# A change to a kernel

A Trainium2 kernel in raw Bass. Each change is traced through the code before it is run; then its result is given, and at the end why.

## The inputs

From the reference program:

~~~python
kernel_name = 'mk_decoder_postln_d1_seqx_r8_1de5f0'
~~~

The reference program's inputs, by name, type and shape:

~~~text
x: float32 [4, 512, 128]
ctx_1024: float32 [4, 77, 128]
L0_attn_Wq: float32 [16, 128, 64]
L0_attn_Wk: float32 [16, 128, 64]
L0_attn_Wv: float32 [16, 128, 64]
L0_attn_bq: float32 [16, 64]
L0_attn_bk: float32 [16, 64]
L0_attn_bv: float32 [16, 64]
L0_attn_Wo: float32 [1024, 128]
L0_attn_bo: float32 [128]
L0_xattn_Wq: float32 [128, 128]
L0_xattn_Wk: float32 [128, 128]
L0_xattn_Wv: float32 [128, 128]
L0_xattn_Wo: float32 [128, 128]
L0_ffn_kernel: bfloat16 [128, 128]
L0_ffn_input_scale: float32 [1]
L0_ffn_kernel_scale: float32 [1]
L0_ffn_bias: bfloat16 [128]
~~~

## The kernel

This version passes the check below. Parts that the changes do not touch are left out, as marked.

~~~python
import numpy as np
import concourse.bass as bass
from concourse import mybir
from contextlib import ExitStack
B, S, E = 4, 512, 128
H, D = 16, 64
T = 128
NT = S // T
PAIRS = H // 2
UNITS = PAIRS * B
HALF = [slice(0, D), slice(D, 2 * D)]
def self_attention(nc, banks, attn_t, xT, w_qkv, b_qk, causal, ident_f, later, later_in):
    f32, f32r, bf16 = mybir.dt.float32, mybir.dt.float32r, mybir.dt.bfloat16
    ALU, ACT, AX = mybir.AluOpType, mybir.ActivationFunctionType, mybir.AxisListType
    ctx = ExitStack()
    with ctx:
        sb = lambda name, shape, dt=f32: ctx.enter_context(nc.sbuf_tensor(name, shape, dt))
        sem = lambda name: ctx.enter_context(nc.semaphore(name))
        x_t = sb("x_t", [128, B * S])
        x_hi = sb("x_hi", [128, B * S], f32r)
        x_lo = sb("x_lo", [128, B * S], f32r)
        w_all = sb("w_all", [128, PAIRS, 3, 2 * D])
        w_hi = sb("w_hi", [128, PAIRS, 2, 2 * D], f32r)
        w_lo = sb("w_lo", [128, PAIRS, 2, 2 * D], f32r)
        bias_qk = sb("bias_qk", [128, 2, PAIRS])
        neg_mask = sb("neg_mask", [128, S])
        unused = sb("unused", [128, 2, NT, S], bf16)
        ident_r = sb("ident_r", [128, 128])
        ones64 = sb("ones64", [128, D])
        ones_r = sb("ones_r", [128, 128], f32r)
        q_hi, q_lo, k_hi, k_lo = (sb(n, [128, 2, S], f32r) for n in ("q_hi", "q_lo", "k_hi", "k_lo"))
        v_nat = sb("v_nat", [128, 4, NT, 2 * D])
        neg_max = sb("neg_max", [128, 2, NT, 128])
        shift = sb("shift", [128, 2, S], f32r)
        probs = sb("probs", [128, 2, 2560])
        p_sum = sb("p_sum", [128, 2, 2, S - T])
        ln_sum = sb("ln_sum", [128, S])
        r_near = sb("r_near", [128, S])
        r_neg = sb("r_neg", [128, S])
        st = banks[:, 0:2, :]
        mx = banks[:, 2:4, :]
        aux = [banks[:, 4, :], banks[:, 5, :]]
        o_ps = banks[:, 6, :]
        su = banks[:, 7, :]
        x_in = [sem(f"x_in{b}") for b in range(B)]
        w_in, w_rest_in, const_in = sem("w_in"), sem("w_rest_in"), sem("const_in")
        x_hi_out, x_lo_out, w_hi_out, w_lo_out, filled = (
            sem("x_hi_out"), sem("x_lo_out"), sem("w_hi_out"), sem("w_lo_out"), sem("filled"))
        q_done, k_done, v_done, rows_done = sem("q_done"), sem("k_done"), sem("v_done"), sem("rows_done")
        max_done, st_done, o_done, sum_done = sem("max_done"), sem("st_done"), sem("o_done"), sem("sum_done")
        qh_out, kh_out, v_out, rows_out, exp_out = (
            sem("qh_out"), sem("kh_out"), sem("v_out"), sem("rows_out"), sem("exp_out"))
        ln_out, near_out = sem("ln_out"), sem("near_out")
        ql_out, kl_out, max_out, err_out, neg_out, o_out = (
            sem("ql_out"), sem("kl_out"), sem("max_out"), sem("err_out"), sem("neg_out"), sem("o_out"))
        masked, added, summed = sem("masked"), sem("added"), sem("summed")
        CONSTS = 16 * 3
        AT, STEP = (0, 1024, 1792, 1792 + 256), (512, 384, 384, 384)
        GROUPS = (((0, 0),), ((1, 0),), ((2, 0), (3, 256)))
        FILLS = (((3, 0),), ((2, 0),), ((1, 0), (0, 256)))
        def has(v):
            return 0 <= v < UNITS
        def place(v):
            return v // PAIRS, v % PAIRS
        def p_of(v, j, h, lo, hi):
            at = AT[j] + h * STEP[j]
            return probs[:, v % 2, at + lo:at + hi]
        block = ctx.enter_context(nc.Block())
        @block.tensor
        def _(pe):
            mm = nc.tensor.matmul
            def maxima(v, k):
                if k == 0:
                    pe.wait_ge(qh_out, v + 1)
                    pe.wait_ge(kh_out, v + 1)
                if v or k:
                    pe.wait_ge(max_out, 3 * v + k)
                for i, at in FILLS[k]:
                    n = (i + 1) * T
                    for h in (0, 1):
                        last = mm(mx[:, h, at:at + n], q_hi[HALF[h], v % 2, i * T:(i + 1) * T], k_hi[HALF[h], v % 2, 0:n],
                                  start=True, stop=True)
                last.then_inc(max_done, 1)
            def scores(v, g):
                par = v % 2
                if g == 0:
                    pe.wait_ge(ql_out, v + 1)
                    pe.wait_ge(kl_out, v + 1)
                if v or g:
                    pe.wait_ge(exp_out, 3 * v + g)
                for j, at in GROUPS[g]:
                    ks, n = slice(j * T, (j + 1) * T), S - j * T
                    for c, (k, q) in enumerate(((k_hi, q_hi), (k_hi, q_lo), (k_lo, q_hi))):
                        for h in (0, 1):
                            mm(st[:, h, at:at + n], k[HALF[h], par, ks], q[HALF[h], par, j * T:S],
                               start=(c == 0), stop=False)
                    if g == 0:
                        pe.wait_ge(rows_out, v + 1)
                    for h in (0, 1):
                        last = mm(st[:, h, at:at + n], ones_r[HALF[h], :], shift[HALF[h], par, j * T:S],
                                  start=False, stop=True)
                last.then_inc(st_done, 1)
            def rows(v):
                pe.wait_ge(max_out, 3 * v + 3)
                if v >= 2:
                    pe.wait_ge(neg_out, v - 1)
                for i in range(NT):
                    last = nc.tensor.transpose(su[:, i * T:(i + 1) * T], neg_max[:, v % 2, i, :], ident_r[:, :])
                last.then_inc(rows_done, 1)
            def sums(v):
                pe.wait_ge(summed, v + 1)
                if v + 1 >= UNITS:
                    pe.wait_ge(neg_out, v)
                for h in (0, 1):
                    mm(su[HALF[h], 0:T], ones64[:, :], p_of(v, 0, h, 0, T), start=True, stop=True)
                for h in (0, 1):
                    last = mm(su[HALF[h], T:S], ones64[:, :], p_sum[:, v % 2, h, :], start=True, stop=True)
                last.then_inc(sum_done, 1)
            def weigh(v, blocks):
                if blocks[0] == 0:
                    pe.wait_ge(masked, 3 * v + 3)
                    pe.wait_ge(v_out, v + 1)
                    if v:
                        pe.wait_ge(o_out, v)
                for j in blocks:
                    for h in (0, 1):
                        last = mm(o_ps[HALF[h], j * T:S], v_nat[:, v % 4, j, HALF[h]], p_of(v, j, h, 0, S - j * T),
                                  start=(j == 0), stop=(j == NT - 1))
                if blocks[-1] == NT - 1:
                    last.then_inc(o_done, 1)
            def values(v):
                b, p = place(v)
                if v:
                    pe.wait_ge(kl_out, v)
                elif v == 0:
                    pe.wait_ge(x_in[0], 16)
                if p == 0 and b:
                    pe.wait_ge(x_in[b], 16)
                for i in range(NT):
                    last = mm(aux[1][:, i * T:(i + 1) * T], x_t[:, b * S + i * T:b * S + (i + 1) * T],
                              w_all[:, p, 2, :], start=True, stop=True)
                last.then_inc(v_done, 1)
            def project(v):
                b, p = place(v)
                xs = slice(b * S, (b + 1) * S)
                if b == 0:
                    pe.wait_ge(w_lo_out, p + 1)
                if p == 0:
                    pe.wait_ge(x_lo_out, b + 1)
                if v:
                    pe.wait_ge(ql_out, v)
                for w, done in ((0, q_done), (1, k_done)):
                    if w == 1:
                        pe.wait_ge(v_out, v + 1)
                    mm(aux[w], w_hi[:, p, w, :], x_hi[:, xs], start=True, stop=False)
                    mm(aux[w], w_hi[:, p, w, :], x_lo[:, xs], start=False, stop=False)
                    mm(aux[w], w_lo[:, p, w, :], x_hi[:, xs], start=False, stop=True).then_inc(done, 1)
            def slot(u):
                if has(u):
                    scores(u, 0)
                if has(u + 1):
                    maxima(u + 1, 0)
                if has(u - 1):
                    sums(u - 1)
                if has(u):
                    scores(u, 1)
                if has(u - 1):
                    weigh(u - 1, (0,))
                if has(u + 1):
                    maxima(u + 1, 1)
                if has(u):
                    scores(u, 2)
                if has(u - 1):
                    weigh(u - 1, (1,))
                if has(u + 2):
                    values(u + 2)
                if has(u + 1):
                    maxima(u + 1, 2)
                if has(u - 1):
                    weigh(u - 1, (2, 3))
                if has(u + 2):
                    project(u + 2)
                if has(u + 1):
                    rows(u + 1)
            pe.wait_ge(w_in, 16)
            pe.wait_ge(const_in, CONSTS)
            pe.wait_ge(filled, 1)
            for u in range(-2, UNITS + 1):
                if u == -1:
                    pe.wait_ge(w_rest_in, 16)
                slot(u)
        @block.scalar
        def _(act):
            act.preload_act_table_set("natural_log_exp_and_others")
            def split_x(b):
                act.wait_ge(x_in[b], 16)
                nc.scalar.copy(x_hi[:, b * S:(b + 1) * S], x_t[:, b * S:(b + 1) * S]).then_inc(x_hi_out, 1)
            def exponentials(v, g):
                act.wait_ge(st_done, 3 * v + g + 1)
                j, n = GROUPS[g][0][0], STEP[g]
                nc.scalar.activation(probs[:, v % 2, AT[j]:AT[j] + 2 * n].rearrange("p (h s) -> p h s", h=2),
                                     st[:, :, 0:n], ACT.Exp, scale=D ** -0.5).then_inc(exp_out, 1)
            def slot(u):
                if has(u):
                    act.wait_ge(rows_done, u + 1)
                    nc.scalar.copy(shift[:, u % 2, :], su).then_inc(rows_out, 1)
                    exponentials(u, 0)
                if has(u - 1):
                    act.wait_ge(sum_done, u)
                    nc.scalar.activation(ln_sum[:, :], su, ACT.Ln).then_inc(ln_out, 1)
                if has(u):
                    exponentials(u, 1)
                if has(u - 1):
                    act.wait_ge(ln_out, u)
                    if u >= 2:
                        act.wait_ge(neg_out, u - 1)
                    nc.scalar.activation(r_near[:, :], ln_sum[:, :], ACT.Exp, scale=-1.0).then_inc(near_out, 1)
                if has(u):
                    exponentials(u, 2)
                if has(u + 2):
                    v = u + 2
                    p = place(v)[1]
                    act.wait_ge(v_done, v + 1)
                    nc.scalar.copy(v_nat[:, v % 4, :, :].rearrange("p i d -> p (i d)"), aux[1]).then_inc(v_out, 1)
                    for w, (done, dst, out) in enumerate(((q_done, q_hi, qh_out), (k_done, k_hi, kh_out))):
                        act.wait_ge(done, v + 1)
                        nc.scalar.activation(dst[:, v % 2, :], aux[w], ACT.Identity,
                                             bias=bias_qk[:, w, p:p + 1]).then_inc(out, 1)
            split_x(0)
            act.wait_ge(const_in, CONSTS)
            for u in range(-2, UNITS + 1):
                slot(u)
                if u % PAIRS == 2 and u // PAIRS + 1 < B:
                    split_x(u // PAIRS + 1)
        @block.vector
        def _(dve):
            V = nc.vector
            def split_x(b):
                dve.wait_ge(x_hi_out, b + 1)
                xs = slice(b * S, (b + 1) * S)
                V.tensor_tensor(x_lo[:, xs], x_t[:, xs], x_hi[:, xs].bitcast(f32), ALU.subtract).then_inc(x_lo_out, 1)
            def maxima(v, k):
                if k == 0 and v >= 2:
                    dve.wait_ge(rows_done, v - 1)
                dve.wait_ge(max_done, 3 * v + k + 1)
                for i, at in FILLS[k]:
                    n = (i + 1) * T
                    for h in (0, 1):
                        last = V.tensor_tensor_reduce(
                            out=unused[:, h, i, 0:n], in0=mx[:, h, at:at + n], in1=neg_mask[:, S - n:S], scale=-1.0,
                            scalar=3.0e38, op0=ALU.add, op1=ALU.min, accum_out=neg_max[:, v % 2, i, h * D:h * D + 1])
                last.then_inc(max_out, 1)
            def low_halves(v):
                p = place(v)[1]
                for w, ready, hi, lo, out in ((0, qh_out, q_hi, q_lo, ql_out), (1, kh_out, k_hi, k_lo, kl_out)):
                    dve.wait_ge(ready, v + 1)
                    V.scalar_tensor_tensor(
                        out=lo[:, v % 2, :], in0=aux[w], scalar=bias_qk[:, w, p:p + 1],
                        in1=hi[:, v % 2, :].bitcast(f32), op0=ALU.add, op1=ALU.subtract).then_inc(out, 1)
            def slot(u):
                if has(u + 1):
                    low_halves(u + 1)
                    maxima(u + 1, 0)
                    maxima(u + 1, 1)
                if has(u - 1):
                    dve.wait_ge(near_out, u)
                    V.tensor_tensor(su, su, r_near[:, :], ALU.mult).then_inc(err_out, 1)
                if has(u + 1):
                    maxima(u + 1, 2)
                if has(u - 1):
                    b, p = place(u - 1)
                    dve.wait_ge(err_out, u)
                    if u >= 2:
                        dve.wait_ge(o_out, u - 1)
                    V.scalar_tensor_tensor(out=r_neg[:, :], in0=su, scalar=2.0, in1=r_near[:, :],
                                           op0=ALU.subtract, op1=ALU.mult).then_inc(neg_out, 1)
                    dve.wait_ge(neg_out, u)
                    dve.wait_ge(o_done, u)
                    V.scalar_tensor_tensor(out=attn_t[:, p, b * S:(b + 1) * S], in0=o_ps, scalar=-1.0,
                                           in1=r_neg[:, :], op0=ALU.mult, op1=ALU.mult).then_inc(o_out, 1)
            split_x(0)
            dve.wait_ge(const_in, CONSTS)
            dve.wait_ge(filled, 1)
            for u in range(-1, UNITS + 1):
                slot(u)
                if u % PAIRS == 2 and u // PAIRS + 1 < B:
                    split_x(u // PAIRS + 1)
        @block.gpsimd
        def _(pool):
            def split_w(p):
                if p == 0:
                    pool.wait_ge(w_in, 16)
                elif p == 1:
                    pool.wait_ge(w_rest_in, 16)
                qk = w_all[:, p, 0:2, :]
                nc.gpsimd.tensor_copy(w_hi[:, p, :, :], qk).then_inc(w_hi_out, 1)
                pool.wait_ge(w_hi_out, p + 1)
                nc.gpsimd.tensor_tensor(w_lo[:, p, :, :], qk, w_hi[:, p, :, :].bitcast(f32),
                                        ALU.subtract).then_inc(w_lo_out, 1)
            def causal(blk, pattern):
                return nc.gpsimd.affine_select(out=blk, in_=blk, compare_op=ALU.is_ge, fill=0.0, base=0,
                                               pattern=pattern + [[1, T]], channel_multiplier=-1)
            def slot(u):
                if u + 3 < PAIRS:
                    split_w(u + 3)
                if not has(u):
                    return
                p, acc = probs[:, u % 2, :], p_sum[:, u % 2, :, :]
                heads = lambda j, lo, hi: p[:, AT[j]:AT[j] + 2 * STEP[j]].rearrange(
                    "p (h s) -> p h s", h=2)[:, :, lo:hi] if j < 3 else p[:, AT[2]:AT[2] + 2 * STEP[2]].rearrange(
                    "p (h s) -> p h s", h=2)[:, :, 256 + lo:256 + hi]
                for j in (0, 1):
                    pool.wait_ge(exp_out, 3 * u + j + 1)
                    causal(heads(j, 0, T), [[0, 2]]).then_inc(masked, 1)
                pool.wait_ge(masked, 3 * u + 2)
                if u >= 2:
                    pool.wait_ge(sum_done, u - 1)
                nc.gpsimd.tensor_tensor(acc[:, :, :], heads(0, T, S), heads(1, 0, S - T), ALU.add).then_inc(added, 1)
                pool.wait_ge(exp_out, 3 * u + 3)
                for j in (2, 3):
                    last = causal(heads(j, 0, T), [[0, 2]])
                last.then_inc(masked, 1)
                pool.wait_ge(masked, 3 * u + 3)
                pool.wait_ge(added, 2 * u + 1)
                nc.gpsimd.tensor_tensor(acc[:, :, T:], acc[:, :, T:], heads(2, 0, 2 * T), ALU.add).then_inc(added, 1)
                pool.wait_ge(added, 2 * u + 2)
                nc.gpsimd.tensor_tensor(acc[:, :, 2 * T:], acc[:, :, 2 * T:], heads(3, 0, T), ALU.add).then_inc(summed, 1)
            split_w(0)
            nc.gpsimd.memset(ones64[:, :], 1.0)
            nc.gpsimd.memset(ones_r[:, :].bitcast(f32), 1.0)
            nc.gpsimd.memset(neg_max[:, :, :, :], 0.0).then_inc(filled, 1)
            for u in range(-2, UNITS):
                slot(u)
        @block.sync
        def _(sp):
            sp.dma_start(w_all[:, 0, :, :], w_qkv[:, 0, :, :]).then_inc(w_in, 16)
            for b in range(B):
                sp.dma_start(x_t[:, b * S:(b + 1) * S], xT[:, b * S:(b + 1) * S]).then_inc(x_in[b], 16)
                if b == 0:
                    sp.dma_start(bias_qk[:, :, :], b_qk).then_inc(const_in, 16)
                    sp.dma_start(neg_mask[:, :], causal).then_inc(const_in, 16)
                    sp.dma_start(ident_r[:, :], ident_f).then_inc(const_in, 16)
                    sp.dma_start(w_all[:, 1:, :, :], w_qkv[:, 1:, :, :]).then_inc(w_rest_in, 16)
            for dst, src in later:
                sp.dma_start(dst, src).then_inc(later_in, 16)
HX, DK = 16, 8
C = 77
F = 128
EPS = 1e-5
def rest_of_layer(nc, banks, attn_t, consts, consts_in, x_nat, out):
    wo_s, bo_s, bv_s, ctx_s, wx_s, hmask, gmask, id_f, id_b, fk_s, sc_s, fb_s = consts
    f32, bf16, i32 = mybir.dt.float32, mybir.dt.bfloat16, mybir.dt.int32
    ALU, ACT, AX = mybir.AluOpType, mybir.ActivationFunctionType, mybir.AxisListType
    ctx = ExitStack()
    with ctx:
        sb = lambda name, shape, dt=f32: ctx.enter_context(nc.sbuf_tensor(name, shape, dt))
        sem = lambda name: ctx.enter_context(nc.semaphore(name))
        two = lambda name, shape, dt=f32: [sb(f"{name}{j}", shape, dt) for j in range(2)]
# ... lines 359 to 377 left out
        q2_t = two("q2_t", [128, S])
        mx = two("mx", [128, HX])
        ex = two("ex", [128, HX, C])
        p_t = sb("p_t", [C, 2, HX, T])
# ... lines 382 to 387 left out
        y_b = two("y_b", [128, S], bf16)
        scores = banks[:, 4:8, 0:4 * C].rearrange("p b (h k) -> p b h k", h=4)
        own = [banks[:, 2, :], banks[:, 3, :]]
        wo_ps = [banks[:, 4, :], banks[:, 5, :]]
        tp = [banks[:, 0, :], banks[:, 1, :]]
        tpb = [banks[:, j, 0:S // 2].bitcast(bf16) for j in range(2)]
        PER = 2 * (3 + 1 + 3 + 1 + 8 + 4)
        TWO_PER_TILE, ACT_PARTS = 2 * 2 * NT, 3 * 2 * NT
        (x_nat_in, kv_done, kv_out, heads_out, wo_done, wo_out, y_done, var_out, rstd_out, norm_out, xt_done,
         xt_out, q2_done, q2_out, sc_done, sc_out, max2_out, exp2_out, pt_done, pt_act_out, pt_dve_out, pv_done, o2_out,
         y2_done, quant_out, xqt_done, xqt_out, y3_done, y3_out, link_done, passed2, ffn_k_out, halves_out) = (
            sem(n + "_x") for n in ("""x_nat_in kv_done kv_out heads_out wo_done wo_out y_done var_out rstd_out
            norm_out xt_done xt_out q2_done q2_out sc_done sc_out max2_out exp2_out pt_done pt_act_out pt_dve_out pv_done
            o2_out y2_done quant_out xqt_done xqt_out y3_done y3_out link_done passed2 ffn_k_out halves_out""").split())
        stored = sem("stored")
        LOADS = 16 * len(consts)
        block = ctx.enter_context(nc.Block())
        @block.sync
        def _(sp):
            sp.dma_start(x_s[:, :, :, :], x_nat).then_inc(x_nat_in, 16)
            with sp.Fori(0, B // 2) as it:
                for j in (0, 1):
                    n = it * 2 + j
                    sp.wait_ge(norm_out, it * 6 + (4 + j + 1))
                    sp.dma_start(out[n, :, :, :], y_out[:, bass.ds(n, 1), :, :].rearrange("p o i e -> p (o i) e")
                                 ).then_inc(stored, 16)
            sp.wait_ge(stored, 16 * B)
        @block.tensor
        def _(pe):
            mm = nc.tensor.matmul
            pe.wait_ge(consts_in, LOADS)
            mm(own[0][:, 0:B * C], wx_s[:, 1, :], ctx_s[:, :, :].rearrange("p b k -> p (b k)"),
               start=True, stop=True).then_inc(kv_done, 1)
            for b in range(B):
                last = mm(own[1][0:C, b * E:(b + 1) * E], ctx_s[:, b, :], wx_s[:, 2, :], start=True, stop=True)
            last.then_inc(kv_done, 1)
            for p in range(PAIRS):
                last = mm(tp[0][:, 0:1], wo_s[:, p, :], bv_s[:, p:p + 1], start=(p == 0), stop=(p == PAIRS - 1))
            last.then_inc(kv_done, 1)
            pe.wait_ge(kv_out, 2)
            def four(dst, lhs, rhs, done, transpose=False):
                for i in range(NT):
                    sl = slice(i * T, (i + 1) * T)
                    if transpose:
                        last = nc.tensor.transpose(dst[:, sl], lhs(i), rhs)
                    else:
                        last = mm(dst[:, sl], lhs(i), rhs, start=True, stop=True)
                last.then_inc(done, 1)
            J = (0, 1)
            def project(it):
                for j in J:
                    for p in range(PAIRS):
                        last = mm(wo_ps[j], wo_s[:, p, :], attn_t[:, p, (it * 2 + j) * S:(it * 2 + j + 1) * S],
                                  start=(p == 0), stop=(p == PAIRS - 1))
                    last.then_inc(wo_done, 1)
            def round(it):
                n = lambda j: it * 2 + (j + 1)
                for j in J:
                    pe.wait_ge(wo_out, n(j))
                    four(own[j], lambda i: y_t[j][:, i * T:(i + 1) * T], id_f[:, :], y_done, True)
                for j in J:
                    pe.wait_ge(norm_out, it * 6 + (j + 1))
                    four(own[j], lambda i: xn[j][:, i, :], id_f[:, :], xt_done, True)
                for j in J:
                    pe.wait_ge(xt_out, n(j))
                    mm(own[j], wx_s[:, 0, :], r_s[j][:, :, :].rearrange("p i e -> p (i e)"),
                       start=True, stop=True).then_inc(q2_done, 1)
                pe.wait_ge(q2_out, n(1))
                pe.wait_ge(heads_out, n(1))
                def score(t):
                    j, i = divmod(t, NT)
                    for g in (0, 1):
                        if t > 0:
                            pe.wait_ge(sc_out, it * TWO_PER_TILE + (2 * t + g - 1))
                        for c in (2 * g, 2 * g + 1):
                            last = mm(banks[:, 4 + c, 0:4 * C], q2_t[j][:, i * T:(i + 1) * T],
                                      k_heads[j][:, 4 * c:4 * c + 4, :].rearrange("p h k -> p (h k)"),
                                      start=True, stop=True)
                        last.then_inc(sc_done, 1)
                def transposes(t, f):
                    for h in range(4):
                        last = nc.tensor.transpose(tp[f % 2][0:C, h * T:(h + 1) * T], ex[t % 2][:, 4 * f + h, :],
                                                   id_f[:, :])
                    last.then_inc(pt_done, 1)
                def weigh(t, part):
                    j, i = divmod(t, NT)
                    for a in range(4):
                        for g in range(4):
                            last = mm(own[part][32 * g:32 * g + 32, i * T:(i + 1) * T],
                                      (gm_c[:, a, :], v_heads[j][:, g, a, :])[part], p_t[:, t % 2, 4 * g + a, :],
                                      start=(a == 0), stop=(a == 3))
                    return last
                score(0)
                for t in range(2 * NT + 1):
                    if t + 1 < 2 * NT:
                        score(t + 1)
                    for part in (0, 1):
                        if t < 2 * NT:
                            if part == 0:
                                pe.wait_ge(exp2_out, it * (2 * NT) + (t + 1))
                            if part == 1 or t > 0:
                                pe.wait_ge(pt_act_out, it * ACT_PARTS + (3 * t - 1 + 2 * part))
                            transposes(t, 2 * part)
                            if part == 1:
# ... lines 492 to 522 left out
        def _(act):
            copy = nc.scalar.copy
            act.wait_ge(kv_done, 1)
            copy(k2_s[:, :, :].rearrange("p b k -> p (b k)"), own[0][:, 0:B * C]).then_inc(kv_out, 1)
            act.wait_ge(kv_done, 2)
            copy(v2_s[:, :, :].rearrange("p b e -> p (b e)"), own[1][0:C, :]).then_inc(kv_out, 1)
            act.wait_ge(consts_in, LOADS)
            act.wait_ge(kv_done, 3)
            nc.scalar.activation(bias_y[:, :], tp[0][:, 0:1], ACT.Identity, bias=bo_s[:, 0:1]).then_inc(kv_out, 1)
            act.wait_ge(kv_out, 3)
            with act.Fori(0, B // 2) as it:
                J = (0, 1)
                n = lambda j: it * 2 + (j + 1)
                for j in J:
                    act.wait_ge(wo_done, n(j))
                    nc.scalar.activation(y_t[j][:, :], wo_ps[j], ACT.Identity, bias=bias_y[:, 0:1]).then_inc(wo_out, 1)
                for j in J:
                    act.wait_ge(xt_done, n(j))
                    copy(r_s[j][:, :, :].rearrange("p i e -> p (i e)"), own[j]).then_inc(xt_out, 1)
                for j in J:
                    act.wait_ge(q2_done, n(j))
                    copy(q2_t[j][:, :], own[j]).then_inc(q2_out, 1)
                for t in range(2 * NT):
                    act.wait_ge(sc_out, it * TWO_PER_TILE + (2 * t + 2))
                    nc.scalar.activation(ex[t % 2][:, :, :], ex[t % 2][:, :, :], ACT.Exp,
                                         scale=DK ** -0.5).then_inc(exp2_out, 1)
                    for f in (0, 2, 3):
                        act.wait_ge(pt_done, it * (8 * NT) + (4 * t + f + 1))
                        copy(p_t[:, t % 2, 4 * f:4 * f + 4, :],
                             tp[f % 2][0:C, :].rearrange("p (h s) -> p h s", h=4)).then_inc(pt_act_out, 1)
                for j in J:
                    act.wait_ge(xqt_done, n(j))
                    copy(xq_t[j][:, :], tpb[j]).then_inc(xqt_out, 1)
                for j in J:
                    act.wait_ge(y3_done, n(j))
                    act.wait_ge(ffn_k_out, 1)
                    nc.scalar.activation(y_b[j][:, :], own[j], ACT.Copy, scale=sc_p[:, 0:1]).then_inc(y3_out, 1)
        @block.gpsimd
        def _(pool):
            nc.gpsimd.memset(halves[:, :], -0.5).then_inc(halves_out, 1)
            pool.wait_ge(halves_out, 1)
            with pool.Fori(0, B // 2) as it:
                for l in range(3):
                    for j in (0, 1):
                        c = it * 6 + (2 * l + j + 1)
                        pool.wait_ge(var_out, c)
                        nc.gpsimd.tensor_tensor(rstd[j][:, :], var_e[j][:, :], halves[:, :], ALU.pow).then_inc(rstd_out, 1)
        @block.vector
        def _(dve):
            V = nc.vector
            made = [0, None]
            def link(ins):
                made[0] += 1
                ins.then_inc(link_done, 1)
                dve.wait_ge(link_done, made[0] if made[1] is None else made[1] + made[0])
                dve.sem_inc(passed2, 1)
            def chain(steps, batches=(0, 1)):
                before = [None] * 2
                for step in steps:
                    for j in batches:
                        if before[j] is not None:
                            dve.wait_ge(link_done, before[j] if made[1] is None else made[1] + before[j])
                            dve.sem_inc(passed2, 1)
                        step(j).then_inc(link_done, 1)
                        made[0] += 1
                        before[j] = made[0]
            def rounding(src, scale_r, v, m):
                return (
                    lambda j: V.tensor_scalar(v(j), src(j), scale_r, None, ALU.mult),
                    lambda j: V.tensor_single_scalar(m(j).bitcast(i32), v(j).bitcast(i32), 0x7F800000, ALU.bitwise_and),
                    lambda j: V.tensor_scalar(m(j), m(j), 2.0 ** -6, 1.5 * 2 ** 20, ALU.max, ALU.mult),
                    lambda j: V.tensor_tensor(v(j), v(j), m(j), ALU.add),
                    lambda j: V.tensor_tensor(v(j), v(j), m(j), ALU.subtract),
                    lambda j: V.tensor_tensor(m(j), v(j), v(j), ALU.mult),
                    lambda j: V.tensor_scalar(m(j), m(j), 448.0 ** 2, 3.0e38, ALU.is_gt, ALU.mult),
                    lambda j: V.tensor_scalar(m(j), m(j), 3.0e38, 0.0, ALU.mult, ALU.mult))
            def bn(j):
                for i in range(NT):
                    last = V.bn_stats(out=stats[j][:, i, :], in_=r_s[j][:, i, :])
                return last
            def aggregate(j):
                for i in range(NT):
                    last = V.bn_aggr(out=mv[j][:, i, :], in_=stats[j][:, i, :])
                return last
            def layernorm(*residual):
                chain(residual + (bn, aggregate))
                for j in (0, 1):
                    dve.wait_ge(link_done, made[1] + made[0] - 1 + j)
                    dve.sem_inc(passed2, 1)
                    V.tensor_scalar(var_e[j][:, :], mv[j][:, :, 1], EPS, None, ALU.add).then_inc(var_out, 1)
            dve.wait_ge(consts_in, LOADS)
            V.tensor_copy(gm_c[:, :, :], gmask[0:C, :, :])
# ... lines 615 to 617 left out
            dve.wait_ge(link_done, made[0])
            V.tensor_tensor(fkq[:, :], qv[0][:, 0:F], qm[0][:, 0:F], ALU.add).then_inc(ffn_k_out, 1)
            dve.wait_ge(kv_out, 2)
            dve.wait_ge(x_nat_in, 16)
            base = made[0]
            with dve.Fori(0, B // 2) as it:
                made[0] = base
                made[1] = it * PER
                J = (0, 1)
# ... lines 627 to 638 left out
                def add_heads(j):
                    dve.wait_ge(y_done, n(j))
                    return V.tensor_tensor(flat(r_s[j]), own[j],
                                           x_s[:, bass.ds(it * 2 + j, 1), :, :].rearrange("p o i e -> p (o i e)"), ALU.add)
# ... lines 643 to 650 left out
                def evacuate(t):
                    dve.wait_ge(pt_done, it * (8 * NT) + (4 * t + 2))
                    V.tensor_copy(p_t[:, t % 2, 4:8, :],
                                  tp[1][0:C, :].rearrange("p (h s) -> p h s", h=4)).then_inc(pt_dve_out, 1)
                def normalise(j):
                    dve.wait_ge(pv_done, it * (2 * NT) + NT * (j + 1))
                    link(V.reciprocal(rs2[j][:, :], own[0]))
                    V.tensor_tensor(y_t[j][:, :], own[1], rs2[j][:, :], ALU.mult).then_inc(o2_out, 1)
                for t in range(2 * NT):
# ... lines 660 to 665 left out
                    for g in (0, 1):
# ... lines 667 to 670 left out
                        V.tensor_tensor(ex[t % 2][:, 8 * g:8 * g + 8, :].rearrange("p (b h) k -> p b h k", b=2),
                                        scores[:, 2 * g:2 * g + 2, :, :],
                                        half(mx[t % 2], g).unsqueeze(3).broadcast_to([128, 2, 4, C]),
                                        ALU.subtract).then_inc(sc_out, 1)
                    if t == NT + 1:
                        normalise(0)
                evacuate(2 * NT - 1)
                normalise(1)
                def add_context(j):
                    dve.wait_ge(y2_done, n(j))
                    return V.tensor_tensor(flat(r_s[j]), own[j], flat(xn[j]), ALU.add)
                def add_bias(j):
                    dve.wait_ge(y3_out, n(j))
                    return V.tensor_tensor(xq[j][:, :].rearrange("p (i e) -> p i e", i=NT),
                                           y_b[j][:, :].rearrange("p (i e) -> p i e", i=NT),
                                           fb_s[:, :].unsqueeze(1).broadcast_to([128, NT, F]), ALU.add)
                def add_ffn(j):
                    return V.tensor_tensor(flat(r_s[j]), xq[j][:, :], flat(xn[j]), ALU.add)
                for l in (1, 2):
                    if l == 2:
                        chain((lambda j: V.tensor_copy(x_b[j][:, :], flat(xn[j])),)
                              + rounding(lambda j: x_b[j][:, :], sc_r[:, 0:1], lambda j: qv[j][:, :], lambda j: qm[j][:, :]))
                        for j in J:
                            dve.wait_ge(link_done, made[1] + made[0] - 1 + j)
                            dve.sem_inc(passed2, 1)
                            V.tensor_tensor(xq[j][:, :], qv[j][:, :], qm[j][:, :], ALU.add).then_inc(quant_out, 1)
                        layernorm(add_bias, add_ffn)
                    else:
# ... lines 699 to 708 left out
_INS = ["xT", "w_qkv", "b_qk", "b_v", "causal", "ident", "x_nat", "wo", "b_o", "ctx_t", "w_x", "head_mask",
        "group_mask", "ident_f", "ffn_k", "scales", "ffn_b"]
def program(nc, a, out):
    ctx = ExitStack()
    with ctx:
        banks = ctx.enter_context(nc.psum_tensor("banks", [128, 8, 512], mybir.dt.float32))
        attn_t = ctx.enter_context(nc.sbuf_tensor("attn_t", [128, PAIRS, B * S], mybir.dt.float32))
        f32, bf16 = mybir.dt.float32, mybir.dt.bfloat16
        consts, later = [], []
        for name, shape, dt in (("wo", [128, PAIRS, E], f32), ("b_o", [128, 1], f32), ("b_v", [128, PAIRS], f32),
# ... lines 719 to 722 left out
            t = ctx.enter_context(nc.sbuf_tensor(name + "_s", shape, dt))
            consts.append(t)
            later.append((t[tuple(slice(None) for _ in shape)], a[name]))
        consts_in = ctx.enter_context(nc.semaphore("consts_in"))
        self_attention(nc, banks, attn_t, a["xT"], a["w_qkv"], a["b_qk"], a["causal"], a["ident_f"], later, consts_in)
        rest_of_layer(nc, banks, attn_t, consts, consts_in, a["x_nat"], out)
def kernel(**inputs):
# ... lines 730 to 758 left out
    a = {k: nc.dram_tensor(k, lay[k].shape, mybir.dt.from_np(lay[k].dtype), kind="ExternalInput").ap() for k in _INS}
    out = nc.dram_tensor("out", (B, T, NT, E), mybir.dt.float32, kind="ExternalOutput").ap()
# ... lines 761 to 764 left out
~~~

## The check

Each version is built for the chip and then run in the instruction-level simulator with its race detector on. The run must end, and the outputs must be finite and agree with the reference within bounds. A version can fail by a data race, a semaphore race, a deadlock, NaN or inf, wrong values, a read of memory that it has not written, or a refusal by the build. The simulator fills memory that was never written with NaN and refuses most reads of bytes that still belong to an earlier tile.

## Change 1, to the kernel above

~~~diff
--- before.py
+++ after.py
@@ -24,11 +24,11 @@
         w_lo = sb("w_lo", [128, PAIRS, 2, 2 * D], f32r)
         bias_qk = sb("bias_qk", [128, 2, PAIRS])
         neg_mask = sb("neg_mask", [128, S])
-        unused = sb("unused", [128, 2, NT, S], bf16)
+        unused = sb("unused", [128, 2, S], bf16)
         ident_r = sb("ident_r", [128, 128])
         ones64 = sb("ones64", [128, D])
         ones_r = sb("ones_r", [128, 128], f32r)
-        q_hi, q_lo, k_hi, k_lo = (sb(n, [128, 2, S], f32r) for n in ("q_hi", "q_lo", "k_hi", "k_lo"))
+        q_hi, q_lo, k_hi, k_lo = (sb(n, [128, 3, S], f32r) for n in ("q_hi", "q_lo", "k_hi", "k_lo"))
         v_nat = sb("v_nat", [128, 4, NT, 2 * D])
         neg_max = sb("neg_max", [128, 2, NT, 128])
         shift = sb("shift", [128, 2, S], f32r)
@@ -46,6 +46,7 @@
         w_in, w_rest_in, const_in = sem("w_in"), sem("w_rest_in"), sem("const_in")
         x_hi_out, x_lo_out, w_hi_out, w_lo_out, filled = (
             sem("x_hi_out"), sem("x_lo_out"), sem("w_hi_out"), sem("w_lo_out"), sem("filled"))
+        v_part, qk_part = sem("v_part"), sem("qk_part")
         q_done, k_done, v_done, rows_done = sem("q_done"), sem("k_done"), sem("v_done"), sem("rows_done")
         max_done, st_done, o_done, sum_done = sem("max_done"), sem("st_done"), sem("o_done"), sem("sum_done")
         qh_out, kh_out, v_out, rows_out, exp_out = (
@@ -73,16 +74,18 @@
                 if k == 0:
                     pe.wait_ge(qh_out, v + 1)
                     pe.wait_ge(kh_out, v + 1)
+                    if v:
+                        pe.wait_ge(rows_out, v)
                 if v or k:
                     pe.wait_ge(max_out, 3 * v + k)
                 for i, at in FILLS[k]:
                     n = (i + 1) * T
                     for h in (0, 1):
-                        last = mm(mx[:, h, at:at + n], q_hi[HALF[h], v % 2, i * T:(i + 1) * T], k_hi[HALF[h], v % 2, 0:n],
+                        last = mm(mx[:, h, at:at + n], q_hi[HALF[h], v % 3, i * T:(i + 1) * T], k_hi[HALF[h], v % 3, 0:n],
                                   start=True, stop=True)
                 last.then_inc(max_done, 1)
             def scores(v, g):
-                par = v % 2
+                par = v % 3
                 if g == 0:
                     pe.wait_ge(ql_out, v + 1)
                     pe.wait_ge(kl_out, v + 1)
@@ -97,89 +100,98 @@
                     if g == 0:
                         pe.wait_ge(rows_out, v + 1)
                     for h in (0, 1):
-                        last = mm(st[:, h, at:at + n], ones_r[HALF[h], :], shift[HALF[h], par, j * T:S],
+                        last = mm(st[:, h, at:at + n], ones_r[HALF[h], :], shift[HALF[h], v % 2, j * T:S],
                                   start=False, stop=True)
                 last.then_inc(st_done, 1)
             def rows(v):
                 pe.wait_ge(max_out, 3 * v + 3)
-                if v >= 2:
-                    pe.wait_ge(neg_out, v - 1)
                 for i in range(NT):
-                    last = nc.tensor.transpose(su[:, i * T:(i + 1) * T], neg_max[:, v % 2, i, :], ident_r[:, :])
+                    last = nc.tensor.transpose(mx[:, 0, i * T:(i + 1) * T], neg_max[:, v % 2, i, :], ident_r[:, :])
                 last.then_inc(rows_done, 1)
             def sums(v):
                 pe.wait_ge(summed, v + 1)
-                if v + 1 >= UNITS:
-                    pe.wait_ge(neg_out, v)
+                if has(v + 3):
+                    pe.wait_ge(v_out, v + 4)
+                elif v:
+                    pe.wait_ge(o_out, v)
                 for h in (0, 1):
                     mm(su[HALF[h], 0:T], ones64[:, :], p_of(v, 0, h, 0, T), start=True, stop=True)
                 for h in (0, 1):
                     last = mm(su[HALF[h], T:S], ones64[:, :], p_sum[:, v % 2, h, :], start=True, stop=True)
                 last.then_inc(sum_done, 1)
-            def weigh(v, blocks):
-                if blocks[0] == 0:
-                    pe.wait_ge(masked, 3 * v + 3)
-                    pe.wait_ge(v_out, v + 1)
-                    if v:
-                        pe.wait_ge(o_out, v)
-                for j in blocks:
+            def weigh(v):
+                pe.wait_ge(masked, 3 * v + 3)
+                for j in range(NT):
                     for h in (0, 1):
                         last = mm(o_ps[HALF[h], j * T:S], v_nat[:, v % 4, j, HALF[h]], p_of(v, j, h, 0, S - j * T),
                                   start=(j == 0), stop=(j == NT - 1))
-                if blocks[-1] == NT - 1:
-                    last.then_inc(o_done, 1)
-            def values(v):
+                last.then_inc(o_done, 1)
+            def values(v, part):
                 b, p = place(v)
-                if v:
-                    pe.wait_ge(kl_out, v)
-                elif v == 0:
-                    pe.wait_ge(x_in[0], 16)
-                if p == 0 and b:
-                    pe.wait_ge(x_in[b], 16)
-                for i in range(NT):
-                    last = mm(aux[1][:, i * T:(i + 1) * T], x_t[:, b * S + i * T:b * S + (i + 1) * T],
-                              w_all[:, p, 2, :], start=True, stop=True)
-                last.then_inc(v_done, 1)
-            def project(v):
+                if part == 0:
+                    if v >= 4:
+                        pe.wait_ge(o_out, v - 3)
+                    if p == 0:
+                        pe.wait_ge(x_in[b], 16)
+                else:
+                    pe.wait_ge(v_part, 2 * v + 2)
+                for i in (0, 1):
+                    for h in (0, 1):
+                        at, tile = (h + part) % 2, 2 * ((h + part) % 2) + i
+                        last = mm(banks[:, 6 + at, i * T:(i + 1) * T],
+                                  x_t[HALF[h], b * S + tile * T:b * S + (tile + 1) * T], w_all[HALF[h], p, 2, :],
+                                  start=(part == 0 and i == 0), stop=(part == 1), skip_group_check=True)
+                        if part == 0 and i == 1:
+                            last.then_inc(v_part, 1)
+                        if part == 1 and i == 1:
+                            last.then_inc(v_done, 1)
+            def project(v, part):
                 b, p = place(v)
                 xs = slice(b * S, (b + 1) * S)
-                if b == 0:
-                    pe.wait_ge(w_lo_out, p + 1)
-                if p == 0:
-                    pe.wait_ge(x_lo_out, b + 1)
-                if v:
-                    pe.wait_ge(ql_out, v)
-                for w, done in ((0, q_done), (1, k_done)):
-                    if w == 1:
-                        pe.wait_ge(v_out, v + 1)
-                    mm(aux[w], w_hi[:, p, w, :], x_hi[:, xs], start=True, stop=False)
-                    mm(aux[w], w_hi[:, p, w, :], x_lo[:, xs], start=False, stop=False)
-                    mm(aux[w], w_lo[:, p, w, :], x_hi[:, xs], start=False, stop=True).then_inc(done, 1)
+                if part == 0:
+                    if b == 0:
+                        pe.wait_ge(w_lo_out, p + 1)
+                    if p == 0:
+                        pe.wait_ge(x_lo_out, b + 1)
+                    if v:
+                        pe.wait_ge(ql_out, v)
+                        pe.wait_ge(kl_out, v)
+                else:
+                    pe.wait_ge(qk_part, 2 * v + 2)
+                for c, (w, x) in enumerate(((w_hi, x_hi), (w_hi, x_lo), (w_lo, x_hi))):
+                    for h in (0, 1):
+                        qk = (h + part) % 2
+                        last = mm(aux[qk], w[HALF[h], p, qk, :], x[HALF[h], xs],
+                                  start=(part == 0 and c == 0), stop=(part == 1 and c == 2))
+                        if part == 0 and c == 2:
+                            last.then_inc(qk_part, 1)
+                        if part == 1 and c == 2:
+                            last.then_inc((q_done, k_done)[qk], 1)
             def slot(u):
                 if has(u):
                     scores(u, 0)
                 if has(u + 1):
                     maxima(u + 1, 0)
-                if has(u - 1):
-                    sums(u - 1)
+                if has(u + 2):
+                    project(u + 2, 0)
+                    values(u + 2, 0)
                 if has(u):
                     scores(u, 1)
-                if has(u - 1):
-                    weigh(u - 1, (0,))
+                if u == -2:
+                    project(u + 2, 1)
                 if has(u + 1):
                     maxima(u + 1, 1)
+                if has(u + 2):
+                    values(u + 2, 1)
+                if has(u + 2) and u > -2:
+                    project(u + 2, 1)
                 if has(u):
                     scores(u, 2)
-                if has(u - 1):
-                    weigh(u - 1, (1,))
-                if has(u + 2):
-                    values(u + 2)
                 if has(u + 1):
                     maxima(u + 1, 2)
                 if has(u - 1):
-                    weigh(u - 1, (2, 3))
-                if has(u + 2):
-                    project(u + 2)
+                    sums(u - 1)
+                    weigh(u - 1)
                 if has(u + 1):
                     rows(u + 1)
             pe.wait_ge(w_in, 16)
@@ -203,29 +215,28 @@
             def slot(u):
                 if has(u):
                     act.wait_ge(rows_done, u + 1)
-                    nc.scalar.copy(shift[:, u % 2, :], su).then_inc(rows_out, 1)
+                    nc.scalar.copy(shift[:, u % 2, :], mx[:, 0, :]).then_inc(rows_out, 1)
                     exponentials(u, 0)
+                    exponentials(u, 1)
+                if has(u + 2):
+                    v = u + 2
+                    p = place(v)[1]
+                    act.wait_ge(v_done, 2 * v + 2)
+                    nc.scalar.copy(v_nat[:, v % 4, :, :].rearrange("p (k i) d -> p k (i d)", k=2),
+                                   banks[:, 6:8, 0:2 * T]).then_inc(v_out, 1)
+                    for w, (done, dst, out) in enumerate(((q_done, q_hi, qh_out), (k_done, k_hi, kh_out))):
+                        act.wait_ge(done, v + 1)
+                        nc.scalar.activation(dst[:, v % 3, :], aux[w], ACT.Identity,
+                                             bias=bias_qk[:, w, p:p + 1]).then_inc(out, 1)
+                if has(u):
+                    exponentials(u, 2)
                 if has(u - 1):
                     act.wait_ge(sum_done, u)
                     nc.scalar.activation(ln_sum[:, :], su, ACT.Ln).then_inc(ln_out, 1)
-                if has(u):
-                    exponentials(u, 1)
-                if has(u - 1):
                     act.wait_ge(ln_out, u)
                     if u >= 2:
                         act.wait_ge(neg_out, u - 1)
                     nc.scalar.activation(r_near[:, :], ln_sum[:, :], ACT.Exp, scale=-1.0).then_inc(near_out, 1)
-                if has(u):
-                    exponentials(u, 2)
-                if has(u + 2):
-                    v = u + 2
-                    p = place(v)[1]
-                    act.wait_ge(v_done, v + 1)
-                    nc.scalar.copy(v_nat[:, v % 4, :, :].rearrange("p i d -> p (i d)"), aux[1]).then_inc(v_out, 1)
-                    for w, (done, dst, out) in enumerate(((q_done, q_hi, qh_out), (k_done, k_hi, kh_out))):
-                        act.wait_ge(done, v + 1)
-                        nc.scalar.activation(dst[:, v % 2, :], aux[w], ACT.Identity,
-                                             bias=bias_qk[:, w, p:p + 1]).then_inc(out, 1)
             split_x(0)
             act.wait_ge(const_in, CONSTS)
             for u in range(-2, UNITS + 1):
@@ -247,28 +258,30 @@
                     n = (i + 1) * T
                     for h in (0, 1):
                         last = V.tensor_tensor_reduce(
-                            out=unused[:, h, i, 0:n], in0=mx[:, h, at:at + n], in1=neg_mask[:, S - n:S], scale=-1.0,
+                            out=unused[:, h, at:at + n], in0=mx[:, h, at:at + n], in1=neg_mask[:, S - n:S], scale=-1.0,
                             scalar=3.0e38, op0=ALU.add, op1=ALU.min, accum_out=neg_max[:, v % 2, i, h * D:h * D + 1])
                 last.then_inc(max_out, 1)
-            def low_halves(v):
+            def low_half(v, w):
                 p = place(v)[1]
-                for w, ready, hi, lo, out in ((0, qh_out, q_hi, q_lo, ql_out), (1, kh_out, k_hi, k_lo, kl_out)):
-                    dve.wait_ge(ready, v + 1)
-                    V.scalar_tensor_tensor(
-                        out=lo[:, v % 2, :], in0=aux[w], scalar=bias_qk[:, w, p:p + 1],
-                        in1=hi[:, v % 2, :].bitcast(f32), op0=ALU.add, op1=ALU.subtract).then_inc(out, 1)
+                ready, hi, lo, out = ((qh_out, q_hi, q_lo, ql_out), (kh_out, k_hi, k_lo, kl_out))[w]
+                dve.wait_ge(ready, v + 1)
+                V.scalar_tensor_tensor(
+                    out=lo[:, v % 3, :], in0=aux[w], scalar=bias_qk[:, w, p:p + 1],
+                    in1=hi[:, v % 3, :].bitcast(f32), op0=ALU.add, op1=ALU.subtract).then_inc(out, 1)
             def slot(u):
                 if has(u + 1):
-                    low_halves(u + 1)
                     maxima(u + 1, 0)
                     maxima(u + 1, 1)
+                if has(u + 2):
+                    low_half(u + 2, 0)
+                if has(u + 1):
+                    maxima(u + 1, 2)
+                if has(u + 2):
+                    low_half(u + 2, 1)
                 if has(u - 1):
+                    b, p = place(u - 1)
                     dve.wait_ge(near_out, u)
                     V.tensor_tensor(su, su, r_near[:, :], ALU.mult).then_inc(err_out, 1)
-                if has(u + 1):
-                    maxima(u + 1, 2)
-                if has(u - 1):
-                    b, p = place(u - 1)
                     dve.wait_ge(err_out, u)
                     if u >= 2:
                         dve.wait_ge(o_out, u - 1)
@@ -281,7 +294,7 @@
             split_x(0)
             dve.wait_ge(const_in, CONSTS)
             dve.wait_ge(filled, 1)
-            for u in range(-1, UNITS + 1):
+            for u in range(-2, UNITS + 1):
                 slot(u)
                 if u % PAIRS == 2 and u // PAIRS + 1 < B:
                     split_x(u // PAIRS + 1)
~~~

### Trace

1. Hunks in order.
 - `unused` shrinks to [128,2,S]; q/k hi and lo get three slots.
 - New semaphores `v_part`, `qk_part`.
 - PE `maxima` adds a wait on `rows_out`; indices become `v % 3`, with `shift` still `v % 2`.
 - `rows` writes bank 2 instead of bank 7.
 - `sums` waits on `v_out` or `o_out`; `weigh` is one piece and loses two waits.
 - `values` and `project` split into two parts over K halves, on banks 6/7 and 4/5.
 - PE slot order changes. ACT moves `shift`, the v copy and the q/k copies. DVE splits `low_halves`, indexes `unused` by `at`, and starts at u=-2.

2. `unused`. Fills now overlap: k=0 writes 0:512, k=1 writes 0:384, k=2 writes 0:256 and 256:384. Is there an unordered double write? Within k=2 the ranges are disjoint. Between fills, PE waits `max_out` 3v+k before the matmuls whose `max_done` DVE awaits, so each fill is ordered after the last.

3. Three slots. At slot u ACT writes `q_hi[(u+2)%3]`, last used by unit u-1. Has `scores(u-1,2)` read it fully? ACT earlier waited `st_done` 3(u-1)+3 in `exponentials(u-1,2)`; unit u-1's maxima came before that on PE. DVE's own read of the old `q_hi` ended before `ql_out`, which `project` waited for. `q_lo` follows `qh_out`. Units u, u+1, u+2 occupy distinct slots.

4. Bank 2 for `rows`. `rows(v)` waits `max_out` 3v+3, so DVE has read all fills of v. ACT copies `mx[:, 0, :]` after `rows_done`. The next writer, `maxima(v+1,0)`, waits `rows_out` v+1 and `max_out` 3v+3. For v=0 there is no earlier row. Bank 2 is closed both ways, and the removed `neg_out` wait belonged to bank 7.

5. Row tiles in `project`. Operands on partitions 0-63 and 64-127 are different row tiles; the Trainium skill's PSUM page says two row tiles may not write one bank together. Part 0: h=0 goes to bank 4, h=1 to bank 5. Part 1: h=0 goes to bank 5, h=1 to bank 4. Can part 1 start while part 0 is still writing? `pe.wait_ge(qk_part, 2 * v + 2)` needs both part-0 final matmuls, one increment each, 2 per unit. The next unit's part 0 waits `ql_out` v and `kl_out` v, so readers of both banks are finished. Flags: start only at part 0, c=0; all six K-half products reach each bank. `q_done` and `k_done` rise once per unit.

6. Row tiles in `values`. Part 0: h=0 puts tiles 0,1 in bank 6, h=1 tiles 2,3 in bank 7; part 1 crosses, after `v_part` 2v+2. Does i=1 with start false add to stale data? The i=0 start clears the whole bank's bits over all four quadrants, so columns 128:256 are overwritten; part 1 then adds. Each tile gets both K halves. `v_done` rises twice per unit, and ACT waits 2v+2. The ACT copy has shape [128,2,256] on both sides, and tiles land at indices 2k+i, as computed. Readings of two banks in one ACT instruction are already used by `st`.

7. Who frees banks 6 and 7 before `values(v,0)`? For v=4 (slot 2), it waits `o_out` 1: unit 0's su and o_ps reads are done, since DVE computes `r_neg` before `o_out`. Middle, v=17: `o_out` 14 covers unit 13, whose sums ran in slot 14, the slot just before. The v copy of v-1 is covered because `sums(v-4)` waited `v_out` v. For v=1,2,3 no such wait stands. Is the copy of v-1 finished? `project(v,0)`, issued just before, waits `ql_out` v, which follows `qh_out` v, produced by an ACT instruction queued after the v copy. The skill's PSUM page calls the ScalarE queue strict FIFO; completion order is the inference here, and the loss of a direct wait leaves a small residue. In practice `v_done` and the q copy are about a whole activation apart, and `kl_out` follows a second one.

8. `sums(v)` and `weigh(v)`. In slot u, v=u-1: `v_out` v+4 means `values(v+3)` was evacuated from banks 6 and 7, and that `values` had itself waited `o_out` v for v>=1. Last trips: v=29 waits `o_out` 29, v=31 waits `o_out` 31, so earlier reads of both banks are over. The deleted `v_out` v+1 wait in `weigh` is implied by `v_out` v+4; for v=29..31 `sums(28)` already waited `v_out` 32, the total. `v_nat[v%4]` is rewritten only after `values(v)` waited `o_out` v-3, so unit v-4 has been weighed.

9. Cycles. Slot -2: PE runs project(0) and values(0); ACT needs `v_done` 2, `q_done` 1, `k_done` 1; DVE does both low halves. Slot -1: `maxima(0,0)` needs `qh_out` 1; `project(1,0)` needs `ql_out` 1; `maxima(0,1)` needs `max_out` 1; DVE's `low_half(1,0)` needs `qh_out` 2, produced after `project(1,1)`, which PE issues before `maxima(0,2)`. Closed. Slot 0: ACT takes `rows_done` 1, exps 0 and 1, then v and q/k, then exp 2; PE puts `scores(0,2)` after `project(2,1)`. Same order. Slot 2: `values(4,0)` waits `o_out` 1, from DVE's slot 1, which needs `near_out` 1 and `o_done` 1, both from slot 1. Final slot 32: `sums(31)`, Ln, near and the DVE tail run straight through.

10. Remaining buffers. `probs[u%2]`: ACT's exp waits `st_done` 3u+1, from matmuls after `weigh(u-2)`; matmuls complete in order by the TensorE page. `shift[u%2]` was read by scores(u-2), awaited by ACT. `neg_max` still waits `rows_done` v-1. `r_near` still waits `neg_out` u-1, `ln_sum` still has `ln_out`. `project` for p waits `w_lo_out` p+1; Pool's split_w runs a slot or more ahead. DVE's `const_in` wait precedes slot -2.

11. Space: q/k grow by 4 x 2048 = 8192 bytes and `unused` drops 6144, net +2048 bytes per partition. Visible attention tensors plus `attn_t` come to 197952 bytes; the constants' shapes are partly left out, so the total cannot be formed. A refusal there stays a small possibility.

12. Weighing: no step reaches a failure. The riskiest new access is `values(v, 0)` in banks 6 and 7, closed by `pe.wait_ge(o_out, v - 3)` together with `pe.wait_ge(v_out, v + 4)` in `sums`, and for v<4 by `pe.wait_ge(ql_out, v)`. The row-tile hazard is closed by `qk_part` and `v_part`. The forecast is a pass, with the leftover risk in a race report or in space.

Verdict before the run: it passes the check (chance of passing: 83 in 100).

### Result

The version passed the check. It also gave the right result on a Trainium2 chip.

## Why change 1 passed

A near version failed with a data race:

~~~text
PsumBankConflict: PSUM bank conflict (core 0): PE WRITE(banks) and the earlier PE WRITE(banks) both use PSUM bank 5, partitions 0-31, and nothing orders them: the earlier instruction is PE instruction #6 and engine PE is only synchronized with PE instructions through #0. PSUM collision: two Tensor Engine matmuls from different row tiles (stationary operands at SBUF partitions 64 and 0, tiling mode 64x128) write the same PSUM bank quadrant (partitions 0-127 and 0-127) without ordering. The PE array runs different row tiles of one tiling mode concurrently; on trn2 this is NRT error 1004 (PSUM_COLLISION) at 4 or more fp32 columns per matmul and silently wrong sums at 1-2 columns.
[cut]
~~~

From that version to this one:

~~~diff
--- before.py
+++ after.py
@@ -47,4 +47,5 @@
         x_hi_out, x_lo_out, w_hi_out, w_lo_out, filled = (
             sem("x_hi_out"), sem("x_lo_out"), sem("w_hi_out"), sem("w_lo_out"), sem("filled"))
+        v_part, qk_part = sem("v_part"), sem("qk_part")
         q_done, k_done, v_done, rows_done = sem("q_done"), sem("k_done"), sem("v_done"), sem("rows_done")
         max_done, st_done, o_done, sum_done = sem("max_done"), sem("st_done"), sem("o_done"), sem("sum_done")
@@ -133,4 +134,6 @@
                     if p == 0:
                         pe.wait_ge(x_in[b], 16)
+                else:
+                    pe.wait_ge(v_part, 2 * v + 2)
                 for i in (0, 1):
                     for h in (0, 1):
@@ -139,6 +142,8 @@
                                   x_t[HALF[h], b * S + tile * T:b * S + (tile + 1) * T], w_all[HALF[h], p, 2, :],
                                   start=(part == 0 and i == 0), stop=(part == 1), skip_group_check=True)
-                if part == 1:
-                    last.then_inc(v_done, 1)
+                        if part == 0 and i == 1:
+                            last.then_inc(v_part, 1)
+                        if part == 1 and i == 1:
+                            last.then_inc(v_done, 1)
             def project(v, part):
                 b, p = place(v)
@@ -152,4 +157,6 @@
                         pe.wait_ge(ql_out, v)
                         pe.wait_ge(kl_out, v)
+                else:
+                    pe.wait_ge(qk_part, 2 * v + 2)
                 for c, (w, x) in enumerate(((w_hi, x_hi), (w_hi, x_lo), (w_lo, x_hi))):
                     for h in (0, 1):
@@ -157,4 +164,6 @@
                         last = mm(aux[qk], w[HALF[h], p, qk, :], x[HALF[h], xs],
                                   start=(part == 0 and c == 0), stop=(part == 1 and c == 2))
+                        if part == 0 and c == 2:
+                            last.then_inc(qk_part, 1)
                         if part == 1 and c == 2:
                             last.then_inc((q_done, k_done)[qk], 1)
@@ -213,5 +222,5 @@
                     v = u + 2
                     p = place(v)[1]
-                    act.wait_ge(v_done, v + 1)
+                    act.wait_ge(v_done, 2 * v + 2)
                     nc.scalar.copy(v_nat[:, v % 4, :, :].rearrange("p (k i) d -> p k (i d)", k=2),
                                    banks[:, 6:8, 0:2 * T]).then_inc(v_out, 1)
~~~

The easiest place to break is the split of each contraction into two 64-partition halves. `HALF[0]` and `HALF[1]` operands sit in different row tiles, and both halves must accumulate into the same bank: part 0 puts h=0 in `aux[0]` and h=1 in `aux[1]`, part 1 crosses them. The Trainium skill's PSUM page states the rule: different row tiles may not access one bank at the same time, and software must order them. The message states the same rule.

What keeps it right is `pe.wait_ge(qk_part, 2 * v + 2)` in `project` and `pe.wait_ge(v_part, 2 * v + 2)` in `values`. Each part-0 stream's last matmul increments, two per unit, so part 1 starts only after both streams end.

The near version lacked both semaphores. Its message names PSUM bank 5, which is `aux[1]`, with stationary operands at SBUF partitions 64 and 0. That fits part 0's h=1 writes against part 1's h=0 write in `project`. Banks 6 and 7 carry the same pattern in `values`; no run printed shows that conflict.

The same edit puts an increment on each part-1 stream of `values`, so `v_done` rises twice and ACT waits `2 * v + 2`.

The trace in hindsight. The forecast was right. Steps 5 and 6 decided it: they found the two row tiles crossing banks and the `qk_part` and `v_part` counts of two per unit, the lines the near version lacked.



Step 7 left a residue for v=1 to 3, resting on the ScalarE FIFO and an inferred completion order; the pass settles it for the checker, and the chip run gave the right result. Step 11 rested on constants partly left out; the build accepted the space.

To carry over. When a matmul's contraction is split over partition halves that accumulate into one PSUM bank, check that a wait or an explicit drain separates the two row tiles' writes, and that it covers every concurrent stream's last matmul.
